# A change to a kernel

A Trainium2 kernel in raw Bass. Each change is traced through the code before it is run; then its result is given, and at the end why.

## The inputs

The reference program's inputs, by name, type and shape:

~~~text
x: float32 [2, 2048, 512]
ctx_1024: float32 [2, 77, 512]
L0_attn_W_in: float32 [1552, 512]
L0_attn_conv_w: float32 [1536, 4]
L0_attn_conv_b: float32 [1536]
L0_attn_A_param: float32 [16]
L0_attn_dt_bias: float32 [16]
L0_attn_W_out: float32 [512, 512]
L0_xattn_q_w: float32 [512, 512]
L0_xattn_q_b: float32 [512]
L0_xattn_k_w: float32 [512, 512]
L0_xattn_k_b: float32 [512]
L0_xattn_v_w: float32 [512, 512]
L0_xattn_v_b: float32 [512]
L0_xattn_o_w: float32 [512, 512]
L0_xattn_o_b: float32 [512]
L0_ffn_slot_query: float32 [1, 16, 512]
L0_ffn_d_Wq: float32 [512, 512]
L0_ffn_d_Wk: float32 [512, 512]
L0_ffn_d_Wv: float32 [512, 512]
L0_ffn_d_Wo: float32 [512, 512]
L0_ffn_d_bq: float32 [512]
L0_ffn_d_bk: float32 [512]
L0_ffn_d_bv: float32 [512]
L0_ffn_d_bo: float32 [512]
L0_ffn_c_Wq: float32 [512, 512]
L0_ffn_c_Wk: float32 [512, 512]
L0_ffn_c_Wv: float32 [512, 512]
L0_ffn_c_Wo: float32 [512, 512]
L0_ffn_c_bq: float32 [512]
L0_ffn_c_bk: float32 [512]
L0_ffn_c_bv: float32 [512]
L0_ffn_c_bo: float32 [512]
L0_ffn_e_ln_g: float32 [16, 512]
L0_ffn_e_ln_b: float32 [16, 512]
L0_ffn_e_W1: float32 [16, 512, 2048]
L0_ffn_e_b1: float32 [16, 2048]
L0_ffn_e_Wg: float32 [16, 512, 2048]
L0_ffn_e_bg: float32 [16, 2048]
L0_ffn_e_W2: float32 [16, 2048, 512]
L0_ffn_e_b2: float32 [16, 512]
~~~

## The kernel

This version passes the check below. Parts that the changes do not touch are left out, as marked.

~~~python
from contextlib import ExitStack
import concourse.bass as bass
import concourse.mybir as mybir
F32 = mybir.dt.float32
ALU = mybir.AluOpType
ACT = mybir.ActivationFunctionType
AX = mybir.AxisListType
P = 128
BATCH, SEQ, D = 2, 2048, 512
TOKENS = BATCH * SEQ
TILES = TOKENS // P
CHUNKS = SEQ // P
KC = D // P
HEADS = 16
HD = D // HEADS
HG = P // HD
GROUPS = HEADS // HG
# ... lines 18 to 22 left out
SLOTS = 16
SROWS = HEADS * SLOTS
SM = SROWS // P
# ... lines 26 to 28 left out
SCALE = float(HD) ** -0.5
NEG = -3.0e38
UNIT = 4096
UNITS = 6
FQ = F // 4
def broadcast(ap, shape):
    return ap.broadcast_to(shape)
BT = 2 * P
BLOCKS = SEQ // BT
# ... lines 38 to 44 stand in the diff
CONV0_AT = XT_AT - CT * BT
PROJ0_AT = CONV0_AT - CT * PROJ_W
CONV1_AT = PROJ0_AT - CT * BT
PROJ1_AT = CONV1_AT - CT * PROJ_W
class Stage:
    def __init__(self, nc, tag, arena=None, room=0, lends=False):
        self.nc, self.tag, self.stack, self.arena, self.room, self.used, self.taken, self.lends = nc, tag, ExitStack(), arena, room, 0, [], lends
    def __enter__(self):
        return self
    def __exit__(self, *a):
# ... lines 55 to 57 left out
        return self.stack.__exit__(*a)
    def sb(self, name, shape):
        size = 1
        for n in shape[1:]:
            size *= n
        if self.arena is not None and self.used + size <= self.room:
            flat = self.arena[0:shape[0], self.used:self.used + size]
            self.used += size
            return shaped(flat, shape)
        return self.stack.enter_context(self.nc.sbuf_tensor(f"{self.tag}_{name}", shape, F32))
    def banks(self, n=8):
        return [self.stack.enter_context(self.nc.psum_tensor(f"{self.tag}_bank{i}", [P, 512], F32)) for i in range(n)]
# ... lines 70 to 76 left out
ROWS = BATCH * SLOTS
# ... lines 78 to 85 left out
    def sb(self, shape):
        size = 1
        for n in shape[1:]:
            size *= n
        flat = self.space[0:shape[0], self.at:self.at + size]
        self.at += size
        assert self.at <= self.end
        return shaped(flat, shape)
def shaped(flat, shape):
    names = "abcd"[:len(shape) - 1]
    dims = dict(zip(names, shape[1:]))
    return flat.rearrange(f"p ({' '.join(names)}) -> p {' '.join(names)}", **dims)
def wait_later(eng, sem, value):
    if not isinstance(value, int) or value > 0:
        eng.wait_ge(sem, value)
# ... lines 101 to 110 stand in the diff
        pe.wait_ge(hold["xT_in"][b % 2], 16 * (b // 2 + 1))
    wait_later(pe, s["proj_out"], q - 1)
    for i, m in enumerate(PAIRS[q % NP]):
        for k in range(KC):
            last = nc.tensor.matmul(bank[:, i * BT:(i + 1) * BT], hold["win"][:, k, m * P:(m + 1) * P],
                                    hold["xT"][b % 2][:, k, :], start=(k == 0), stop=(k == KC - 1))
    last.then_inc(s["proj_done"], 1)
def take_pair(nc, act, hold, q, bank):
    s, b, taps, convb = hold["mix"], q // NP, hold["taps"], hold["convb"]
    m0 = PAIRS[q % NP][0]
    proj, conv = hold["proj"][b % 2], hold["conv"][b % 2]
    act.wait_ge(s["proj_done"], q + 1)
    if q >= 2 * NP:
        act.wait_ge(s["convCB"], cb_pairs(q - 2 * NP))
        act.wait_ge(s["y_done"], 2 * (b - 2) + 2)
    if b:
        act.wait_ge(s["proj_out"], q - NP + 1)
        nc.scalar.activation(proj[:, m0:m0 + 2, 0:HALO], hold["proj"][(b - 1) % 2][:, m0:m0 + 2, BT:BT + HALO], ACT.Copy).then_inc(s["halo_done"], 1)
    nc.scalar.activation(proj[:, m0:m0 + 2, HALO:], bank[:].rearrange("p (m t) -> p m t", m=2), ACT.Copy).then_inc(s["halo_done"], 1)
    for i in range(2):
        last = nc.scalar.activation(conv[:, m0 + i, :], bank[:, i * BT:(i + 1) * BT], ACT.Identity, bias=convb[:, m0 + i:m0 + i + 1], scale=taps[:, m0 + i, HALO:TAPS])
    last.then_inc(s["proj_out"], 1)
def halo_steps(q):
    return q + 1 + max(0, q + 1 - NP)
def weigh_taps(nc, act, hold, q):
    s, b, taps = hold["mix"], q // NP, hold["taps"]
    m0, n = PAIRS[q % NP][0], x_pairs(q)
    proj, product = hold["proj"][b % 2], hold["product"][(n - 1) % 2]
    act.wait_ge(s["halo_done"], halo_steps(q))
    wait_later(act, s["convX"], n - 2)
    if b == 0:
        act.wait_ge(s["halo_zeros"], 1)
    for k in range(HALO):
        for i in range(2):
            last = nc.scalar.activation(product[:, k, i, :], proj[:, m0 + i, k:k + BT], ACT.Copy, scale=taps[:, m0 + i, k:k + 1])
    last.then_inc(s["prod_done"], 1)
def add_taps(nc, pool, hold, q):
    s, b = hold["mix"], q // NP
    m0, n = PAIRS[q % NP][0], x_pairs(q)
    conv, product = hold["conv"][b % 2][:, m0:m0 + 2, :], hold["product"][(n - 1) % 2]
    pool.wait_ge(s["proj_out"], q + 1)
    pool.wait_ge(s["prod_done"], n)
    for k in range(HALO):
        if k:
            pool.wait_ge(s["convX_step"], 2 * (n - 1) + k)
        last = nc.gpsimd.tensor_tensor(conv, conv, product[:, k, :, :], ALU.add)
        last.then_inc(s["convX_step"] if k < HALO - 1 else s["convX"], 1)
def convolve(nc, dve, hold, q):
    s, b, taps = hold["mix"], q // NP, hold["taps"]
    m0, n = PAIRS[q % NP][0], cb_pairs(q)
    proj, conv = hold["proj"][b % 2], hold["conv"][b % 2]
    dve.wait_ge(s["proj_out"], q + 1)
    dve.wait_ge(s["halo_done"], halo_steps(q))
    if b == 0:
        dve.wait_ge(s["halo_zeros"], 1)
    for k in range(HALO):
        if k:
            dve.wait_ge(s["conv_step"], 2 * (n - 1) + k)
        for i in range(2):
            last = nc.vector.scalar_tensor_tensor(conv[:, m0 + i, :], proj[:, m0 + i, k:k + BT], taps[:, m0 + i, k:k + 1],
                                                  conv[:, m0 + i, :], ALU.mult, ALU.add)
        last.then_inc(s["conv_step"] if k < HALO - 1 else s["convCB"], 1)
def tables_stage(nc, io, hold):
    with Stage(nc, "tab", hold["arena"], PROJ0_AT, lends=True) as st:
        wdt = st.sb("wdt", [P, KC, HD])
# ... lines 176 to 179 left out
        zrelu = st.sb("zrelu", [P, BATCH, 512])
        zexp = zln = zabs
        arow = zrelu
# ... lines 183 to 197 left out
        wq, wkT = hold["q_w"], hold["o_w"]
        spare = Place(hold["space"], hold["rows_at"], hold["rows_at"] + 2048)
        ctxT = spare.sb([P, KC, BATCH * CTX])
        kb = st.sb("kb", [P, GROUPS])
        qb = st.sb("qb", [P, GROUPS])
# ... lines 203 to 217 stand in the diff
        def small_loads(act):
            act.wait_ge(s["zeros"], 3)
            for q in range(QB):
                act.dma_start(bias[HD * q:HD * q + HEADS, :], io["dt_bias"].rearrange("(h o) -> h o", o=1)).then_inc(s["small"], 16)
                act.dma_start(apar[HD * q:HD * q + HEADS, :], io["A_param"].rearrange("(h o) -> h o", o=1)).then_inc(s["small"], 16)
        SMALL_AP = 2 * QB * 16
        with nc.Block() as block:
            @block.sync
            def _(sp):
# ... lines 227 to 243 left out
                sp.wait_ge(s["zeros"], 1)
# ... lines 245 to 248 left out
                sp.dma_start(hold["convb"][:], io["conv_b"]).then_inc(s["taps_in"], 16)
                weights_in(wv, io["v_w"], s["vw_in"])
                token_rows(2)
                sp.dma_start(vb[:], broadcast(io["v_b"].rearrange("(o n) -> o n", o=1), [CTX, D])).then_inc(s["vb_in"], 16)
                for i in range(3, 2 * KC):
# ... lines 254 to 260 stand in the diff
                weights_in(wkT, io["d_WkT"], s["kT_in"])
                mixer_tokens(1)
                weights_in(hold["wout"], io["WoutT"], hold["mixer_in"])
                sp.wait_ge(s["rates_out"], 1)
                for b in range(BATCH):
                    for i in range(2):
# ... lines 267 to 270 left out
            def _(pool):
                nc.gpsimd.memset(wdt[:], 0.0).then_inc(s["zeros"], 1)
                nc.gpsimd.memset(bias[:], 0.0).then_inc(s["zeros"], 1)
                nc.gpsimd.memset(apar[:], 0.0).then_inc(s["zeros"], 1)
                nc.gpsimd.memset(hold["ident"][:], 0.0).then_inc(s["zeros"], 1)
                nc.gpsimd.memset(tri[:], 1.0).then_inc(s["zeros"], 1)
                nc.gpsimd.memset(ones[:], 1.0).then_inc(s["zeros"], 1)
                nc.gpsimd.memset(hold["mask"][:], 0.0).then_inc(s["zeros"], 1)
                pool.wait_ge(s["zeros"], 7)
                nc.gpsimd.affine_select(out=hold["ident"][:], in_=hold["ident"][:], compare_op=ALU.not_equal, fill=1.0, base=0,
                                        pattern=[[-1, P]], channel_multiplier=1).then_inc(s["consts"], 1)
                nc.gpsimd.affine_select(out=tri[:], in_=tri[:], compare_op=ALU.is_ge, fill=0.0, base=0,
                                        pattern=[[1, P]], channel_multiplier=-1).then_inc(s["consts"], 1)
# ... lines 284 to 294 stand in the diff
                    b, k = i // KC, i % KC
                    pe.wait_ge(blk_in[i % 3], 16 * (i // 3 + 1))
                    for q in range(QB):
                        last = nc.tensor.matmul(bank[b][HD * q:HD * (q + 1), :], wdt[:, k, :], xblk[i % 3][:, q * 512:(q + 1) * 512],
                                                start=(k == 0), stop=(k == KC - 1))
                    last.then_inc(s["blk_used"], 1)
                def keep_busy(n):
                    for i in range(n):
                        nc.tensor.matmul(bank[6][:, 0:P], hold["ident"][:], hold["ident"][:], start=True, stop=True)
# ... lines 304 to 317 left out
                def turn_steps(b):
                    pe.wait_ge(s["kbd_done"], 1)
                    pe.wait_ge(s["consts"], 2)
                    pe.wait_ge(s["a_ready"], 2 - b)
                    for sub in range(4):
                        last = nc.tensor.transpose(bank[2 + b][:, sub * P:(sub + 1) * P], arow[:, b, sub * P:(sub + 1) * P], hold["ident"][:])
                    last.then_inc(s["a_turned"], 1)
                def project(q):
                    pe.wait_ge(win_in[q // 2], 16)
                    project_pair(nc, pe, hold, q, PROJ[q % 2])
                pe.wait_ge(s["consts"], 1)
                keep_busy(6)
                keys()
                project(0)
# ... lines 332 to 339 left out
                project(1)
# ... lines 341 to 343 left out
                project(2)
# ... lines 345 to 348 left out
                nc.tensor.matmul(bank[1][:], ones[:], atok[:], start=True, stop=True).then_inc(s["sums1"], 1)
                project(3)
                pe.wait_ge(s["exp_ready"], 1)
                pe.wait_ge(s["cum_ready"], 1)
                nc.tensor.matmul(bank[0][:], tri[:], neg[:], start=True, stop=True)
                nc.tensor.matmul(bank[1][:], ones[:], neg[:], start=True, stop=True).then_inc(s["sums2"], 1)
# ... lines 355 to 366 stand in the diff
                    for i in range(2):
                        last = nc.tensor.transpose(RATES[:, (2 * b + i) * P:(2 * b + i + 1) * P], rate[:, b, i * 8:(i + 1) * 8, :], hold["ident"][:])
                last.then_inc(s["rates_turned"], 1)
                pe.wait_ge(s["kT_in"], 16)
                pe.wait_ge(s["sq_ready"], 1)
                pe.wait_ge(s["norm_steps"], 1)
                for k in range(KC):
                    for g in range(GROUPS):
                        last = nc.tensor.matmul(M1[k][:, g * HG * SLOTS:(g + 1) * HG * SLOTS], wkT[:, g, k * P:(k + 1) * P],
                                                sqbd[:, g, :, :], start=True, stop=True)
                    last.then_inc(s["m1_ready"], 1)
                pe.wait_ge(s["rates_out"], 1)
                for g in range(GROUPS):
                    half = (g % 2) * HG * SLOTS
# ... lines 381 to 393 stand in the diff
                for b in range(BATCH):
                    act.wait_ge(s["blk_used"], KC * (b + 1))
                    nc.scalar.activation(zabs[:, b, :], bank[b][:], ACT.Abs, bias=bias[:]).then_inc(s["softplus"], 1)
                    act.wait_ge(s["softplus"], 2 * b + 1)
                    nc.scalar.activation(zexp[:, b, :], zabs[:, b, :], ACT.Exp, scale=-1.0).then_inc(s["softplus"], 1)
                    if b == 0:
                        take(1)
                for b in (1, 0):
                    act.wait_ge(s["softplus"], 2 * b + 2)
                    nc.scalar.activation(zln[:, b, :], zexp[:, b, :], ACT.Ln, bias=1.0).then_inc(s["logs"], 1)
                take(2)
                act.wait_ge(s["cum_ready"], 1)
                nc.scalar.activation(neg[:], cum[:], ACT.Exp, scale=-1.0).then_inc(s["exp_ready"], 1)
# ... lines 407 to 414 stand in the diff
                    act.wait_ge(s["m1_ready"], k + 1)
                    nc.scalar.activation(hold["m1"][:, k, :], M1[k][:, 0:SROWS], ACT.Copy).then_inc(s["m1_done"], 1)
            def running_sums(dve, sums, carry, out, first, before):
                def flat(x):
                    return x[:].rearrange("p b h c -> p (b h c)")
# ... lines 420 to 423 left out
                nc.vector.memset(carry[:, :, :, 0], 0.0).then_inc(s["carry_steps"], 1)
                dve.wait_ge(s["carry_steps"], first + 2)
                return nc.vector.tensor_tensor(flat(out), sums, flat(carry), ALU.add)
            @block.vector
            def _(dve):
# ... lines 429 to 434 stand in the diff
                for i in range(GROUPS // 2):
                    gs = slice(2 * i, 2 * i + 2)
                    last = nc.vector.tensor_tensor(hold["k"][:, :, gs, :].rearrange("p b g s -> p g b s"),
                                                   bank[2 + i][:].rearrange("p (g r) -> p g r", g=2)[:, :, 0:BATCH * CTX].rearrange("p g (b s) -> p g b s", b=BATCH),
                                                   broadcast(kb[:, gs].unsqueeze(2).unsqueeze(3), [P, 2, BATCH, CTX]), ALU.add)
                last.then_inc(s["kbd_done"], 1)
# ... lines 441 to 444 left out
                for b in range(BATCH):
                    dve.wait_ge(s["softplus"], 2 * b + 1)
                    nc.vector.tensor_scalar(zrelu[:, b, :], bank[b][:], bias[:], 0.0, ALU.add, ALU.max).then_inc(s["dt_steps"], 1)
                    dve.wait_ge(s["dt_steps"], 2 * b + 1)
                    nc.vector.tensor_scalar(zrelu[:, b, :], zrelu[:, b, :], apar[:], None, ALU.mult).then_inc(s["dt_steps"], 1)
                dve.wait_ge(s["dt_steps"], 2 * BATCH)
                for i, b in enumerate((1, 0)):
                    dve.wait_ge(s["logs"], i + 1)
                    nc.vector.scalar_tensor_tensor(arow[:, b, :], zln[:, b, :], apar[:], zrelu[:, b, :], ALU.mult, ALU.add).then_inc(s["a_ready"], 1)
# ... lines 454 to 459 left out
                convolve(nc, dve, hold, NX)
# ... lines 461 to 471 left out
                nc.vector.tensor_tensor(rate[:, 1, :, :].rearrange("p c (h g) -> p c g h", g=GROUPS), by_head(pos[:, 0, :, :]),
                                        by_head(rnorm[:]), ALU.mult).then_inc(s["tables_done"], 1)
                dve.wait_ge(s["q_ready"], 1)
                for h in range(HG):
                    r = slice(h * HD, (h + 1) * HD)
# ... lines 477 to 484 stand in the diff
MAGIC = 0x5F3759DF
def norm_stats(nc, sem, x, stats):
    for i in range(len(x)):
        last = nc.vector.bn_stats(stats[:, i, 0:6], x[i])
    last.then_inc(sem, 1)
# ... lines 490 to 495 left out
        last = nc.vector.bn_aggr(stats[:, i, 6:8], stats[:, i, 0:6])
# ... lines 497 to 509 left out
        last = nc.vector.scalar_tensor_tensor(y, t, 1.5, y, ALU.add, ALU.mult)
# ... lines 511 to 538 left out
        last = nc.vector.tensor_scalar(out[i], x[i], stats[:, i, 6:7], stats[:, i, 9:10], ALU.subtract, ALU.mult)
    return last
def mixer_parts(nc, io, hold, st):
# ... lines 542 to 544 left out
    scores = st.sb("scores", [P, HG, GROUPS, P])
# ... lines 546 to 552 left out
    bank, SC = hold["banks"], hold["score_banks"]
    PROJ, BTURN, XTURN, SCORE = bank[0:2], bank[2], bank[3], [SC[:, i, :] for i in range(4)]
# ... lines 555 to 559 left out
    rate_v = io["rates"].rearrange("(c h n) t -> c h n t", c=CHUNKS, h=HG)
    LAST = CHUNKS - 1
    LAST_PAIR = BLOCKS * NP - 1
    def load_turned(sp, b):
        sp.wait_ge(s["proj_done"], NP * (b - 1))
        sp.dma_start(hold["xT"][b % 2][:], io["xT"][:, b * BT:(b + 1) * BT].rearrange("(k p) n -> p k n", p=P)).then_inc(xT_in[b % 2], 16)
    def load_rates(sp, c):
        wait_later(sp, s["yT_done"], 2 * (c - 1))
        for h in range(HG):
            sp.dma_start(rateT[c % 2][h * HD:(h + 1) * HD, :, :], broadcast(rate_v[c, h].unsqueeze(0), [HD, BATCH * GROUPS, P])).then_inc(rate_in[c % 2], 16)
# ... lines 570 to 574 left out
        sp.dma_start(x1_v[c * P:(c + 1) * P, :, :], x1[c % 2][:]).then_inc(x1_stored[c % 2], 16)
    def outputs(c):
        return OUT if c < LAST else LAST_OUT
    def project(pe, q):
        if q <= LAST_PAIR:
            project_pair(nc, pe, hold, q, PROJ[q % 2])
# ... lines 581 to 593 stand in the diff
        last.then_inc(s["x_turned"], 1)
    def score(pe, c):
        at, conv = (c % 2) * P, hold["conv"][c // 2 % 2]
        wait_later(pe, s["res_done"], 2 * c)
        for g in range(GROUPS):
            for h in range(HG):
                r = slice(h * HD, (h + 1) * HD)
# ... lines 601 to 608 left out
    def weigh_steps(pe, c):
# ... lines 610 to 614 left out
        pe.wait_ge(s["scores_masked"], HG * c + HG)
        for g in range(GROUPS):
            for h in range(HG):
                hh = g * HG + h
                last = nc.tensor.matmul(Y[h * HD:(h + 1) * HD, g * P:(g + 1) * P], xs[:, hh * HD:(hh + 1) * HD], scores[:, h, g, :],
# ... lines 620 to 627 left out
    def take_b(act, c):
        act.wait_ge(s["b_turned"], c + 1)
        wait_later(act, s["state_done"], c)
        nc.scalar.activation(btok[:], BTURN[:], ACT.Copy).then_inc(s["btok_done"], 1)
    def take(act, q):
        if q <= LAST_PAIR:
            take_pair(nc, act, hold, q, PROJ[q % 2])
            if q % NP < NX:
                weigh_taps(nc, act, hold, q)
# ... lines 637 to 643 left out
    def weigh_x(dve, c):
        dve.wait_ge(s["x_turned"], c + 1)
        wait_later(dve, s["y_done"], c)
        nc.vector.tensor_tensor(xs[:].rearrange("p (h d) -> p h d", h=HEADS), XTURN[:].rearrange("p (h d) -> p h d", h=HEADS),
                                broadcast(hold["decay"][:, c, :].unsqueeze(2), [P, HEADS, HD]), ALU.mult).then_inc(s["xs_done"], 1)
    def mask_scores(dve, c):
        dve.wait_ge(s["scores_done"], c + 1)
        for h in range(HG):
            nc.vector.tensor_tensor(scores[:, h, :, :], SCORE[h].rearrange("p (g l) -> p g l", g=GROUPS),
                                    broadcast(hold["tri"][:].unsqueeze(1), [P, GROUPS, P]), ALU.mult).then_inc(s["scores_masked"], 1)
    def advance_state(dve, c):
        dve.wait_ge(s["y_done"], c + 1)
        dve.wait_ge(s["state_done"], c + 1)
        for h in range(HG):
            r = slice(h * HD, (h + 1) * HD)
            last = nc.vector.tensor_tensor(state[r, :, r], STATE[r, :].rearrange("p (g q) -> p g q", g=GROUPS)[:, :, r], state[r, :, r], ALU.add)
        last.then_inc(s["state_added"], 1)
    def rate_outputs(dve, c):
        dve.wait_ge(s["y_done"], c + 1)
        dve.wait_ge(rate_in[c % 2], 16 * HG * (c // 2 + 1))
# ... lines 664 to 680 left out
    return dict(load_turned=load_turned, load_rates=load_rates, load_residual=load_residual, store=store, project=project, turn=turn, score=score,
                add_to_state=add_to_state, weigh_steps=weigh_steps, project_out=project_out, take_b=take_b, take=take, normalise=normalise,
                weigh_x=weigh_x, mask_scores=mask_scores, advance_state=advance_state, rate_outputs=rate_outputs, residual=residual, norm=norm,
                state=state, x1_stored=x1_stored, last_pair=LAST_PAIR)
def ring_turn(n):
    return n - sum(at < n for at in EXTRA_AT)
# ... lines 687 to 703 left out
        sp.dma_start(dst.rearrange("p (q n) -> p q n", q=2), src.rearrange("o p q n -> (o p) q n")).then_inc(arrived, 16)
MIXER_OVER = 7
LATE_ROWS = {1: CHUNKS - 2, 2: CHUNKS - 1}
LATE_STORES = {2: CHUNKS - 2, 3: CHUNKS - 1}
SLOT_WEIGHTS = {4: ("dwv", "d_Wv"), 5: ("dwo", "d_Wo")}
# ... lines 709 to 716 stand in the diff
            combine = combine_parts(nc, io, hold, ct)
            cross_rows(nc, io, hold, ring, ring_in, st, first, slots, combine)
def cross_rows(nc, io, hold, ring, ring_in, st, first, slots, combine):
    wq, wo, qbias = hold["q_w"], hold["o_w"], hold["qbias"]
    space = hold["space"]
    b = Place(space, B_AT + UNIT // 2, C_AT)
# ... lines 723 to 744 left out
    SC, (TO, AV, TOK, SLOT) = hold["score_banks"], hold["banks"]
    mix = hold["mix"]
    scores = SC[:, :, 0:HG * CTX].rearrange("p i (h s) -> p i h s", s=CTX)
    probs = pr[:].rearrange("p (i h) s -> p i h s", i=HG)
    s = st.sems("ob_in", "zeros", "mix_turned", "x1T_done", "q_done", "qT_done", "sc_done", "masked", "top_done", "shifted", "exp_done",
# ... lines 750 to 764 left out
    def turn_x1(pe, t, u, half):
# ... lines 766 to 770 left out
        for k in range(KC):
            last = nc.tensor.transpose(TOK[:, k * P:(k + 1) * P], x1[u][:, k * P:(k + 1) * P], hold["ident"][:])
        last.then_inc(s["mix_turned"], 1)
    def queries(pe, t):
# ... lines 775 to 777 left out
        for g in range(GROUPS):
            for k in range(KC):
                last = nc.tensor.matmul(AV[:, g * P:(g + 1) * P], wq[:, k, g * P:(g + 1) * P], x1T[:, k, :],
                                        start=(k == 0), stop=(k == KC - 1))
        last.then_inc(s["q_done"], 1)
    def score(pe, t, b):
        pe.wait_ge(s["qT_done"], t + 1)
        if isinstance(t, int) and t == 0:
            pe.wait_ge(mix["scores_masked"], HG * CHUNKS)
        wait_later(pe, s["prT_done"], HG * t)
        for g in range(GROUPS):
            for h in range(HG):
                r = slice(h * HD, (h + 1) * HD)
                last = nc.tensor.matmul(SC[:, h, g * CTX:(g + 1) * CTX], qT[r, g, :], hold["k"][r, b, g, :], start=True, stop=True)
        last.then_inc(s["sc_done"], 1)
    def turn_probs(pe, t):
        pe.wait_ge(s["normed"], t + 1)
        for g in range(GROUPS):
            for h in range(HG):
                last = nc.tensor.transpose(SC[0:CTX, g, h * P:(h + 1) * P], pr[:, h * GROUPS + g, :], hold["ident"][:])
            last.then_inc(s["pr_turned"], 1)
    def weigh_values(pe, t, b):
        pe.wait_ge(s["qT_done"], min(t + 2, TILES) if isinstance(t, int) else t + 2)
        for g in range(GROUPS):
            pe.wait_ge(s["prT_done"], GROUPS * t + g + 1)
            for i in range(HG):
                h, r = g * HG + i, i * HD
                last = nc.tensor.matmul(AV[r:r + HD, g * P:(g + 1) * P], hold["v"][:, b, h * HD:(h + 1) * HD], prT[:, h, :],
# ... lines 806 to 823 left out
    def turn_x2(pe, t, u):
# ... lines 825 to 828 left out
        for k in range(KC):
            last = nc.tensor.transpose(out[:, k * P:(k + 1) * P], x2[u][:, k * P:(k + 1) * P], hold["ident"][:])
# ... lines 831 to 839 left out
    def turn_slots(pe, t):
        pe.wait_ge(s["slot_exp"], t + 1)
        wait_later(pe, s["sp_prT_done"], t)
        for m in range(SM):
            last = nc.tensor.transpose(slot_bank(t)[:, SROWS + m * P:SROWS + (m + 1) * P], sp_pr[:, m, :], hold["ident"][:])
# ... lines 845 to 847 left out
        for m, to in enumerate((TOK, TO)):
# ... lines 849 to 855 left out
    def take_x1T(act, t):
        act.wait_ge(s["mix_turned"], t + 1)
        wait_later(act, s["q_done"], t)
        nc.scalar.activation(x1T[:].rearrange("p k t -> p (k t)"), TOK[:], ACT.Copy).then_inc(s["x1T_done"], 1)
# ... lines 860 to 862 left out
    def take_x2T(act, t, u, half):
# ... lines 864 to 866 left out
        nc.scalar.activation(x2T[u][:].rearrange("p k t -> p (k t)"), turned_bank(t), ACT.Copy).then_inc(s["x2T_done"], 1)
# ... lines 868 to 878 left out
    def take_probsT(act, t):
        wait_later(act, s["av_done"], t)
        for g in range(GROUPS):
            act.wait_ge(s["pr_turned"], GROUPS * t + g + 1)
            nc.scalar.activation(prT[:, g * HG:(g + 1) * HG, :].rearrange("p h t -> p (h t)"), SC[0:CTX, g, :], ACT.Copy).then_inc(s["prT_done"], 1)
# ... lines 884 to 888 left out
    def take_slotsT(act, t):
        act.wait_ge(s["slot_turned"], t + 1)
        wait_later(act, s["z_done"], 2 * t)
        nc.scalar.activation(sp_prT[:], slot_bank(t)[:, SROWS:2 * SROWS], ACT.Copy).then_inc(s["sp_prT_done"], 1)
    def take_yT(act, t):
        act.wait_ge(s["av_done"], t + 1)
        wait_later(act, s["o_done"], t)
        nc.scalar.activation(yT[:].rearrange("p k t -> p (k t)"), AV[:], ACT.Copy).then_inc(s["yT_done"], 1)
    def take_scores(dve, t, causal):
        src = scores
        dve.wait_ge(s["sc_done"], t + 1)
        wait_later(dve, s["pr_turned"], HG * t)
        if causal:
            nc.vector.tensor_tensor(probs, src, broadcast(hold["mask"][:].unsqueeze(1).unsqueeze(2), [P, HG, GROUPS, CTX]), ALU.add).then_inc(s["masked"], 1)
            src = probs
            dve.wait_ge(s["masked"], 1 if t == 0 else 2)
        nc.vector.tensor_reduce(top[:].rearrange("p (i h) -> p i h", i=HG), src, AX.X, ALU.max).then_inc(s["top_done"], 1)
        dve.wait_ge(s["top_done"], t + 1)
        nc.vector.tensor_tensor(probs, src, broadcast(top[:].rearrange("p (i h) -> p i h", i=HG).unsqueeze(3), [P, HG, GROUPS, CTX]),
# ... lines 908 to 913 left out
    def slot_maxima(dve, t, b):
# ... lines 915 to 917 left out
        first = 3 * t
        nc.vector.tensor_reduce(tile_top[:], slot_bank(t)[:, 0:SROWS].rearrange("p (m t) -> p m t", m=SM), AX.X, ALU.max).then_inc(s["slot_step"], 1)
# ... lines 920 to 928 left out
    def denominators(dve, t):
        dve.wait_ge(s["exp_done"], t + 1)
        nc.vector.tensor_reduce(den[:], pr[:], AX.X, ALU.add).then_inc(s["den_done"], 1)
# ... lines 932 to 934 left out
    def slot_sums(dve, t, b):
        st_sum = hold["sum"][:, b, :]
# ... lines 937 to 944 left out
    def add_tokens(dve, t, b):
        if isinstance(t, int) and t == 0:
            dve.wait_ge(s["zeros"], 1)
# ... lines 948 to 983 left out
    with nc.Block() as block:
# ... lines 985 to 1026 left out
            sp.wait_ge(s["res_done"], TILES)
            slots["fetch_biases"](sp)
            store_x2(sp, LAST, 1)
            store_x2T(sp, LAST, 1)
            slots["stream"](sp)
            combine["feed"](sp)
# ... lines 1033 to 1039 stand in the diff
                first["score"](pe, c)
                first["project"](pe, q)
                first["add_to_state"](pe, c)
                first["weigh_steps"](pe, c)
                first["project"](pe, q + 1)
                first["project_out"](pe, c)
                first["project"](pe, q + 2)
# ... lines 1047 to 1097 left out
        def _(act):
            first["take"](act, NP)
            for c in range(END):
                q = 3 * c + NP + 1
                first["take_b"](act, c)
                first["take"](act, q)
                if c == END - 2:
                    first["take"](act, q + 1)
                if c:
                    first["normalise"](act, c - 1)
                if c != END - 2:
                    first["take"](act, q + 1)
                first["take"](act, q + 2)
# ... lines 1111 to 1153 left out
        def _(dve):
            nc.vector.memset(hold["top"][:], NEG)
            nc.vector.memset(hold["sum"][:], 0.0)
            dve.wait_ge(mix["zeros"], 1)
            def taps(q):
                if q <= MAIN and q % NP >= NX:
                    convolve(nc, dve, hold, q)
            for c in range(END):
                q = 3 * c + NP + 1
# ... lines 1163 to 1228 left out
        def _(pool):
            nc.gpsimd.memset(first["state"][:], 0.0).then_inc(mix["zeros"], 1)
            for q in range(NP, MAIN + 1):
                if q % NP < NX:
                    add_taps(nc, pool, hold, q)
# ... lines 1234 to 1236 left out
            def step(t, u, half, seq):
# ... lines 1238 to 1240 left out
                if isinstance(t, int) and t == 0:
                    pool.wait_ge(mix["res_done"], BATCH * CHUNKS)
                    nc.gpsimd.memset(hold["z"][:], 0.0).then_inc(s["zeros"], 1)
# ... lines 1244 to 1253 left out
def expert_parts(nc, io, hold, ring, ring_in, st):
# ... lines 1255 to 1262 left out
    aoT = d.sb([P, GROUPS, BATCH, SLOTS])
    o = d.sb([P, P])
    hT = d.sb([P, KC, ROWS])
    fold = d.sb([P, ROWS])
# ... lines 1267 to 1277 left out
    hold["kb2"] = d.sb([P, BATCH, GROUPS, HG * SLOTS])
# ... lines 1279 to 1295 left out
    kbd = shaped(gu[:], [P, GROUPS, BATCH, HG, SLOTS])
    vbd = shaped(guT[:].rearrange("p i r -> p (i r)"), [P, GROUPS, BATCH, HG, SLOTS])
    TO, AV, TOK, SLOT = hold["banks"]
    bank = hold["all_banks"] = [hold["score_banks"][:, i, :] for i in range(4)] + [AV, SLOT, TOK, TO]
    AO, WO = bank[5], bank[1]
    slot_w_in = hold["slot_w_in"]
    s = st.sems("dbv_in", "rows_in", "small_w_in", "kv_w_in", "cwq_in", "cwo_in", "zeros", "consts", "rsum_done", "zn_done", "shares_done",
# ... lines 1303 to 1334 left out
    def expert(pe, e, u, half):
        first = isinstance(e, int) and e == 0
# ... lines 1337 to 1357 left out
        for i in range(4):
            last = nc.tensor.transpose(bank[2][:, i * P:(i + 1) * P], gu[:].rearrange("r (p i) -> r i p", i=4)[:, i, :], hold["ident"][:])
# ... lines 1360 to 1452 left out
    def spread_bias(pool):
        pool.wait_ge(s["dbv_in"], 16)
        nc.gpsimd.tensor_copy(dbvb[:], broadcast(dbv[:].unsqueeze(2), [P, GROUPS, ROWS])).then_inc(s["zeros"], 1)
    def constants(pool):
        nc.gpsimd.memset(pick[:], 0.0).then_inc(s["zeros"], 1)
        nc.gpsimd.memset(fold[:], 0.0).then_inc(s["zeros"], 1)
        nc.gpsimd.memset(even[:], 0.0).then_inc(s["zeros"], 1)
        nc.gpsimd.memset(quarter[:], 0.0).then_inc(s["zeros"], 1)
        pool.wait_ge(s["zeros"], 5)
        q4 = quarter[:].rearrange("p q (b r) -> p q b r", b=BATCH)
        nc.gpsimd.affine_select(out=q4, in_=q4, compare_op=ALU.not_equal, fill=1.0, base=0,
                                pattern=[[-1, 4], [0, BATCH], [-4, SLOTS]], channel_multiplier=1).then_inc(s["consts"], 1)
        p4 = pick[:].rearrange("p e (b r) -> p e b r", b=BATCH)
        nc.gpsimd.affine_select(out=p4, in_=p4, compare_op=ALU.not_equal, fill=1.0, base=0,
                                pattern=[[1, EXPERTS], [0, BATCH], [-1, SLOTS]], channel_multiplier=0).then_inc(s["consts"], 1)
        for q in range(4):
            if q:
                pool.wait_ge(s["consts"], 2 * q + 2)
            nc.gpsimd.affine_select(out=fold[:], in_=fold[:], compare_op=ALU.not_equal, fill=1.0, base=-q * ROWS,
                                    pattern=[[-1, ROWS]], channel_multiplier=1).then_inc(s["consts"], 1)
            nc.gpsimd.affine_select(out=even[:], in_=even[:], compare_op=ALU.not_equal, fill=0.25, base=-q * ROWS,
                                    pattern=[[0, 4], [-1, ROWS]], channel_multiplier=1).then_inc(s["consts"], 1)
    def clear(pool):
        pool.wait_ge(s["small_w_in"], 4 * 16)
        nc.gpsimd.tensor_copy(cbqb[:], broadcast(cbq[:].unsqueeze(2), [P, GROUPS, P])).then_inc(s["zeros"], 1)
        wait_done(pool, EXPERTS)
        nc.gpsimd.memset(kbd[:], 0.0).then_inc(s["zeros"], 1)
        nc.gpsimd.memset(vbd[:], 0.0).then_inc(s["zeros"], 1)
    def keep_busy(pe, n, into=2):
        for i in range(n):
            nc.tensor.matmul(bank[into][:, 0:P], hold["ident"][:], hold["ident"][:], start=True, stop=True)
    def turn_tokens(pe, b):
        for m in range(SM):
            i = b * SM + m
            pe.wait_ge(s["zn_done"], i + 1)
            for k in range(KC):
                last = nc.tensor.transpose(bank[i][:, k * P:(k + 1) * P], hold["z"][:, b, m, k * P:(k + 1) * P], hold["ident"][:])
            last.then_inc(s["slots_pe"], 1)
    def attend(pe, b, groups):
        half = HG * SLOTS
# ... lines 1493 to 1504 left out
    def output_bias(pe):
        pe.wait_ge(slot_w_in, 2 * 16)
        pe.wait_ge(s["zeros"], 1)
# ... lines 1508 to 1511 left out
    def multiply(pe):
# ... lines 1513 to 1520 left out
        for i in range(2):
            keep_busy(pe, 4)
            pe.wait_ge(s["ln_step"], (2, 4)[i])
            if i == 0:
                pe.wait_ge(s["consts"], 10)
# ... lines 1526 to 1528 left out
        nc.tensor.transpose(bank[6][:, 0:KC * ROWS], h, hold["ident"][:]).then_inc(s["slots_pe"], 1)
        experts(pe, lambda e, u, half: expert(pe, e, u, half))
        nc.tensor.matmul(bank[5][:, 0:KC * ROWS], o[:], hold["ident"][:], start=True, stop=False, skip_group_check=True)
        keep_busy(pe, 2)
        pe.wait_ge(s["tail_dve"], Y4_DONE)
        for k in range(KC):
            last = nc.tensor.matmul(bank[5][:, k * ROWS:(k + 1) * ROWS], y4.rearrange("r (j k) -> r k j", k=KC)[:, k, :], fold[:],
# ... lines 1536 to 1545 left out
        for src, bk, ready, count in ((k4, bank[4], s["tail_act"], K4_OUT), (v4, bank[5], s["tail_dve"], V4_OUT)):
            pe.wait_ge(ready, count)
            for g in range(GROUPS):
                last = nc.tensor.matmul(bk[:, g * ROWS:(g + 1) * ROWS], src[:, g * P:(g + 1) * P], fold[:], start=True, stop=True)
# ... lines 1550 to 1557 left out
        pe.wait_ge(s["zeros"], 6)
# ... lines 1559 to 1562 left out
    def value_outputs(pe):
        pe.wait_ge(s["cwo_in"], 16)
        pe.wait_ge(s["tail_dve"], VBD_DONE)
        half = HG * SLOTS
# ... lines 1567 to 1574 left out
    def own_rows(hh):
        r = slice(hh * HD, (hh + 1) * HD)
        return r, AO[r, :].rearrange("p (gb h q) -> p gb h q", h=HG, q=SLOTS)[:, :, hh, :].rearrange("p (g b) q -> p g b q", g=GROUPS)
    def take_tokens(act, b):
        for m in range(SM - b):
            act.wait_ge(s["slots_pe"], b * SM + m + 1)
            nc.scalar.activation(znT[:, :, b, m * P:(m + 1) * P], bank[b * SM + m][:].rearrange("p (k r) -> p k r", k=KC),
                                 ACT.Copy).then_inc(s["znT_done"], 1)
    def activate_all(act):
        act.wait_ge(s["slots_pe"], AO_DONE)
        for hh in (2, 3):
            r, src = own_rows(hh)
            last = nc.scalar.activation(aoT[r, :, :, :], src, ACT.Copy)
# ... lines 1588 to 1590 left out
        nc.scalar.activation(k4[:], bank[6][:], ACT.Copy).then_inc(s["tail_act"], 1)
        for k in range(KC):
            act.wait_ge(s["tail_pe"], M2_DONE + k + 1)
            nc.scalar.activation(hold["m2"][:, :, k, :].rearrange("p b (g r) -> p g b r", g=GROUPS),
                                 bank[k][:].rearrange("p (g b r) -> p g b r", g=GROUPS, b=BATCH), ACT.Copy).then_inc(s["tail_act"], 1)
        act.wait_ge(s["tail_pe"], KB_DONE)
        nc.scalar.activation(hold["kb2"][:].rearrange("p b g r -> p g b r"), bank[6][:].rearrange("p (g b r) -> p g b r", g=GROUPS, b=BATCH),
                             ACT.Copy, scale=SCALE).then_inc(s["tail_act"], 1)
    def invert_sums(dve, b):
        nc.vector.reciprocal(rsum[:, b, :], hold["sum"][:, b, :]).then_inc(s["rsum_done"], 1)
# ... lines 1601 to 1617 left out
    def normalise(dve):
# ... lines 1619 to 1627 left out
        dve.wait_ge(s["consts"], 10)
# ... lines 1629 to 1677 left out
        dve.wait_ge(s["zeros"], 8)
        for src, dst, bias_, ready in ((bank[4], kbd, cbk, K_DONE), (bank[5], vbd, cbv, V_DONE)):
            dve.wait_ge(s["tail_pe"], ready)
            for hh in range(HG):
                r = slice(hh * HD, (hh + 1) * HD)
                last = nc.vector.tensor_tensor(dst[r, :, :, hh, :], src[r, 0:GROUPS * ROWS].rearrange("p (g b q) -> p g b q", g=GROUPS, b=BATCH),
                                               broadcast(bias_[r, :].unsqueeze(2).unsqueeze(3), [HD, GROUPS, BATCH, SLOTS]), ALU.add)
# ... lines 1685 to 1701 left out
def combine_parts(nc, io, hold, st):
# ... lines 1703 to 1715 left out
    bank = hold["all_banks"]
# ... lines 1717 to 1739 left out
    def turn(pe, i, u):
        pe.wait_ge(s["normed"], i + 1)
        wait_later(pe, s["prT_done"], i - 1)
        for j in range(T2):
            for m in range(SM):
                at = (j * SM + m) * P
                last = nc.tensor.transpose(TURNED[u][:, at:at + P], pr[u][:, j, m * P:(m + 1) * P], hold["ident"][:])
# ... lines 1747 to 1754 left out
    def take_scores(dve, i, u, b):
# ... lines 1756 to 1761 left out
        nc.vector.tensor_reduce(top[u][:], sc[u][:].rearrange("p t (h q) -> p (t h) q", q=SLOTS), AX.X, ALU.max).then_inc(s["top_done"], 1)
    def denominators(dve, i, u):
        dve.wait_ge(s["exp_done"], i + 1)
        nc.vector.tensor_reduce(den[:], pr[u][:].rearrange("p t (h q) -> p (t h) q", q=SLOTS), AX.X, ALU.add).then_inc(s["den_done"], 1)
# ... lines 1766 to 1787 left out
    def take_turned(act, i, u):
        act.wait_ge(s["pr_turned"], i + 1)
        wait_later(act, s["o_done"], T2 * (i - 1))
        nc.scalar.activation(prT[u][:].rearrange("p t m r -> p (t m r)"), TURNED[u][:], ACT.Copy).then_inc(s["prT_done"], 1)
# ... lines 1792 to 1797 left out
    def softmax_shift(pool, i, u):
        pool.wait_ge(s["top_done"], i + 1)
        wait_later(pool, s["pr_turned"], i - 1)
        nc.gpsimd.tensor_tensor(pr[u][:].rearrange("p t (h q) -> p (t h) q", q=SLOTS), sc[u][:].rearrange("p t (h q) -> p (t h) q", q=SLOTS),
                                broadcast(top[u][:].unsqueeze(2), [P, T2 * HEADS, SLOTS]), ALU.subtract).then_inc(s["shifted"], 1)
    def softmax_norm(pool, i, u):
        pool.wait_ge(s["rden_done"], i + 1)
        nc.gpsimd.tensor_tensor(pr[u][:].rearrange("p t (h q) -> p (t h) q", q=SLOTS), pr[u][:].rearrange("p t (h q) -> p (t h) q", q=SLOTS),
                                broadcast(rden[u][:].unsqueeze(2), [P, T2 * HEADS, SLOTS]), ALU.mult).then_inc(s["normed"], 1)
# ... lines 1807 to 1900 left out
def decoder_layer(nc, io):
    with Stage(nc, "all") as keep:
        ring = keep.sb("ring", [P, UNITS, UNIT])
        ring_in = [nc.alloc_semaphore(f"ring_in{i}") for i in range(UNITS)]
        hold = dict(
            arena=ring[:].rearrange("p u n -> p (u n)"),
            ident=keep.sb("ident", [P, P]),
# ... lines 1908 to 1910 left out
            sum=keep.sb("sum", [P, BATCH, SM]),
# ... lines 1912 to 1927 left out
        with Stage(nc, "att") as att:
# ... lines 1929 to 1940 left out
            with Stage(nc, "mxw") as mxw:
# ... lines 1942 to 1947 left out
                hold["decay"] = a.sb([P, CHUNKS, HEADS])
                hold["xT"] = [shaped(hold["arena"][:, XT_AT + i * KC * BT:XT_AT + (i + 1) * KC * BT], [P, KC, BT]) for i in range(2)]
                hold["conv"] = [shaped(hold["arena"][:, at:at + CT * BT], [P, CT, BT]) for at in (CONV0_AT, CONV1_AT)]
                hold["proj"] = [shaped(hold["arena"][:, at:at + CT * PROJ_W], [P, CT, PROJ_W]) for at in (PROJ0_AT, PROJ1_AT)]
                hold["product"] = [w[:].rearrange("p k n -> p (k n)")[:, 0:HALO * 2 * BT].rearrange("p (k m t) -> p k m t", k=HALO, m=2) for w in (hold["dwv"], hold["dwo"])]
# ... lines 1953 to 1958 stand in the diff
          "q_w": "L0_xattn_q_w", "q_b": "L0_xattn_q_b", "k_w": "L0_xattn_k_w", "k_b": "L0_xattn_k_b", "v_w": "L0_xattn_v_w",
          "v_b": "L0_xattn_v_b", "o_w": "L0_xattn_o_w", "o_b": "L0_xattn_o_b"}
for _n in ("d_Wq", "d_Wv", "d_Wo", "d_bq", "d_bk", "d_bv", "c_Wk", "c_Wv", "c_Wo", "c_bq", "c_bk", "c_bv", "c_bo",
           "e_W1", "e_b1", "e_Wg", "e_bg", "e_W2"):
    INPUTS[_n] = "L0_ffn_" + _n
def kernel(**inputs):
# ... lines 1965 to 1974 left out
    slot = np.asarray(inputs["L0_ffn_slot_query"]).reshape(SLOTS, D)
    rows = [slot] + [np.broadcast_to(np.asarray(inputs["L0_ffn_" + n]), (SLOTS, D)) for n in ("d_bo", "e_ln_g", "e_ln_b")] + [np.asarray(inputs["L0_ffn_e_b2"]).reshape(SLOTS, D)]
    rows = np.stack([np.tile(r.reshape(1, SLOTS, P, 4), (BATCH, 1, 1, 1)).transpose(3, 0, 1, 2).reshape(P, P) for r in rows], axis=1)
    arrays["slot_rows"] = np.ascontiguousarray(rows)
    arrays["slotT"] = np.ascontiguousarray(slot.T)
# ... lines 1980 to 1985 left out
    io = {name: nc.dram_tensor(f"in_{name}", a.shape, F32, kind="ExternalInput").ap() for name, a in arrays.items()}
# ... lines 1987 to 1994 left out
~~~

## The check

Each version is built for the chip and then run in the instruction-level simulator with its race detector on. The run must end, and the outputs must be finite and agree with the reference within bounds. A version can fail by a data race, a semaphore race, a deadlock, NaN or inf, wrong values, a read of memory that it has not written, or a refusal by the build. The simulator fills memory that was never written with NaN and refuses most reads of bytes that still belong to an earlier tile.

## Change 1, to the kernel above

~~~diff
--- before.py
+++ after.py
@@ -38,7 +38,7 @@
 PAIRS = ((8, 9), (10, 11), (0, 1), (2, 3), (4, 5), (6, 7))
 NP = len(PAIRS)
 NX = 2
-NCB = NP - NX
+POOL_FIRST = (3, 4)
 PROJ_W = HALO + BT
 ARENA = UNITS * UNIT
 XT_AT = ARENA - 2 * KC * BT
@@ -101,10 +101,12 @@
 MIXER_SEMS = ("zeros", "halo_zeros", "proj_done", "proj_out", "halo_done", "tap_done", "conv_step", "convCB", "prod_done", "convX_step", "convX",
               "b_turned", "btok_done", "x_turned", "xs_done", "scores_done", "scores_masked", "state_done",
               "state_added", "y_done", "yT_done", "out_done", "res_done", "ln_step", "stats_done", "x1_done")
+def on_pool(q):
+    return q % NP < NX or q in POOL_FIRST
 def cb_pairs(q):
-    return NCB * (q // NP) + max(0, q % NP - NX + 1)
+    return sum(not on_pool(i) for i in range(q + 1))
 def x_pairs(q):
-    return NX * (q // NP) + min(q % NP + 1, NX)
+    return sum(on_pool(i) for i in range(q + 1))
 def project_pair(nc, pe, hold, q, bank):
     s, b = hold["mix"], q // NP
     if q % NP == 0:
@@ -203,15 +205,18 @@
         bk = st.sb("bk", [P, GROUPS])
         vb = st.sb("vb", [CTX, D])
         vtok = hold["v"]
-        slotT = st.sb("slotT", [P, KC, SLOTS])
+        slotT = st.sb("slotT", [P, KC, HD])
+        fold = st.sb("fold", [P, SLOTS])
+        q_parts = zrelu[:, 0, :]
         sqbd = spare.sb([P, GROUPS, HG, SLOTS])
-        bank = st.banks()
+        proj, turns = hold["banks"][0:2], hold["banks"][2:4]
+        bank = [hold["score_banks"][:, i, :] for i in range(4)] + [b[:] for b in turns + proj]
         PROJ, RATES = bank[6:8], bank[5]
         M1, KBIAS = (bank[0], bank[1], bank[3], bank[4]), bank[5]
         s = st.sems("consts", "zeros", "small", "wdt_in", "ctx_in", "kb_in", "kw_in", "vw_in", "qw_in", "kT_in", "vb_in", "slot_in", "taps_in", "blk_used",
                     "dt_ready", "softplus", "logs", "dt_steps", "a_ready", "a_turned", "atok_ready", "cum_ready", "exp_ready",
                     "sums1", "sums2", "carry_steps", "norm_steps", "tables_ready", "tables_done", "rates_turned", "rates_out", "rates_stored", "k_ready", "v_ready", "vtok_ready",
-                    "q_ready", "sq_ready", "m1_ready", "kbias_ready", "kbd_done", "m1_done")
+                    "q_parted", "q_taken", "fold_ready", "q_ready", "sq_ready", "m1_ready", "kbias_ready", "kbd_done", "m1_done")
         blk_in = [st.sem(f"blk_in{i}") for i in range(3)]
         win_in = [st.sem(f"win_in{i}") for i in range(3)]
         QB = SEQ // 512
@@ -254,7 +259,8 @@
                     token_rows(i)
                 projection_weights(1)
                 projection_weights(2)
-                sp.dma_start(slotT[:], io["slotT"].rearrange("(k p) n -> p k n", p=P)).then_inc(s["slot_in"], 16)
+                sp.wait_ge(s["zeros"], 9)
+                sp.dma_start(slotT[:, :, 0:SLOTS], io["slotT"].rearrange("(k p) n -> p k n", p=P)).then_inc(s["slot_in"], 16)
                 for dst, src in ((qb, io["d_bq"]), (bk, io["d_bk"])):
                     sp.dma_start(dst[:], src).then_inc(s["slot_in"], 16)
                 weights_in(wq, io["d_Wq"], s["qw_in"])
@@ -284,11 +290,13 @@
                 nc.gpsimd.affine_select(out=hold["mask"][:], in_=hold["mask"][:], compare_op=ALU.is_ge, fill=NEG, base=0,
                                         pattern=[[-1, CTX]], channel_multiplier=1).then_inc(s["consts"], 1)
                 nc.gpsimd.memset(sqbd[:], 0.0).then_inc(s["zeros"], 1)
+                nc.gpsimd.memset(slotT[:], 0.0).then_inc(s["zeros"], 1)
                 nc.gpsimd.memset(hold["proj"][0][:, :, 0:HALO], 0.0).then_inc(hold["mix"]["halo_zeros"], 1)
                 pool.wait_ge(s["consts"], 2)
                 nc.gpsimd.tensor_copy(hold["tri"][:], tri[:]).then_inc(s["consts"], 1)
-                for q in range(NX):
-                    add_taps(nc, pool, hold, q)
+                for q in range(NP):
+                    if on_pool(q):
+                        add_taps(nc, pool, hold, q)
             @block.tensor
             def _(pe):
                 def step_sizes(i):
@@ -355,12 +363,15 @@
                 project(4)
                 pe.wait_ge(s["qw_in"], 16)
                 pe.wait_ge(s["slot_in"], 3 * 16)
+                for k in range(KC):
+                    last = nc.tensor.matmul(bank[3][k * HD:(k + 1) * HD, :], slotT[:, k, :], wq[:, k, :], start=True, stop=True)
+                last.then_inc(s["q_parted"], 1)
+                project(5)
+                pe.wait_ge(s["fold_ready"], 1)
+                pe.wait_ge(s["q_taken"], 1)
                 for g in range(GROUPS):
-                    for k in range(KC):
-                        last = nc.tensor.matmul(bank[2][:, g * SLOTS:(g + 1) * SLOTS], wq[:, k, g * P:(g + 1) * P], slotT[:, k, :],
-                                                start=(k == 0), stop=(k == KC - 1))
+                    last = nc.tensor.matmul(bank[2][:, g * SLOTS:(g + 1) * SLOTS], q_parts[:, g * P:(g + 1) * P], fold[:], start=True, stop=True)
                 last.then_inc(s["q_ready"], 1)
-                project(5)
                 pe.wait_ge(s["tables_done"], BATCH)
                 pe.wait_ge(s["vtok_ready"], BATCH)
                 for b in range(BATCH):
@@ -381,13 +392,14 @@
                     last = nc.tensor.matmul(KBIAS[half:half + HG * SLOTS, g // 2:g // 2 + 1], sqbd[:, g, :, :], bk[:, g:g + 1],
                                             start=True, stop=True)
                 last.then_inc(s["kbias_ready"], 1)
+                project_pair(nc, pe, hold, NP, PROJ[0])
             @block.scalar
             def _(act):
                 small_loads(act)
                 act.wait_ge(s["small"], SMALL_AP)
                 def take(q):
                     take_pair(nc, act, hold, q, PROJ[q % 2])
-                    if q < NX:
+                    if on_pool(q):
                         weigh_taps(nc, act, hold, q)
                 act.wait_ge(s["taps_in"], 2 * 16)
                 take(0)
@@ -407,8 +419,11 @@
                 nc.scalar.activation(pos[:], cum[:], ACT.Exp).then_inc(s["exp_ready"], 1)
                 act.wait_ge(s["exp_ready"], 1)
                 nc.scalar.activation(hold["decay"][:], neg[:, 0, :, :].rearrange("p h c -> p c h"), ACT.Copy).then_inc(s["tables_ready"], 1)
-                for q in range(3, NP):
-                    take(q)
+                take(3)
+                take(4)
+                act.wait_ge(s["q_parted"], 1)
+                nc.scalar.activation(q_parts, bank[3][:], ACT.Copy).then_inc(s["q_taken"], 1)
+                take(5)
                 act.wait_ge(s["rates_turned"], 1)
                 nc.scalar.activation(rateT[:].rearrange("p i t -> p (i t)"), RATES[:], ACT.Copy).then_inc(s["rates_out"], 1)
                 for k in range(KC):
@@ -429,6 +444,8 @@
                 nc.vector.memset(within[:], 1.0).then_inc(s["carry_steps"], 1)
                 dve.wait_ge(s["carry_steps"], 1)
                 nc.vector.memset(within[:, :, :, 0], 0.0).then_inc(s["carry_steps"], 1)
+                dve.wait_ge(s["consts"], 1)
+                nc.vector.tensor_reduce(fold[:], hold["ident"][:].rearrange("p (k j) -> p j k", k=KC)[:, 0:SLOTS, :], AX.X, ALU.add).then_inc(s["fold_ready"], 1)
                 dve.wait_ge(s["small"], SMALL_AP)
                 dve.wait_ge(s["kb_in"], 16)
                 dve.wait_ge(s["k_ready"], 1)
@@ -477,8 +494,7 @@
                     last = nc.vector.tensor_tensor(sqbd[r, :, h, :], bank[2][r, 0:GROUPS * SLOTS].rearrange("p (g q) -> p g q", g=GROUPS),
                                                    broadcast(qb[r, :].unsqueeze(2), [HD, GROUPS, SLOTS]), ALU.add)
                 last.then_inc(s["sq_ready"], 1)
-                for q in range(NX + 1, NP):
-                    convolve(nc, dve, hold, q)
+                convolve(nc, dve, hold, NP - 1)
                 dve.wait_ge(s["kbias_ready"], 1)
                 nc.vector.tensor_scalar(hold["kbias"][:], KBIAS[:, 0:SM], SCALE, None, ALU.mult).then_inc(s["tables_done"], 1)
 LN_STEPS = 14
@@ -581,13 +597,13 @@
     def turn(pe, c):
         b, at = c // 2, (c % 2) * P
         conv = hold["conv"][b % 2]
-        pe.wait_ge(s["convCB"], NCB * (b + 1))
+        pe.wait_ge(s["convCB"], cb_pairs(NP * (b + 1) - 1))
         wait_later(pe, s["state_added"], c)
         if c < LAST:
             for g in range(GROUPS):
                 last = nc.tensor.transpose(BTURN[:, g * P:(g + 1) * P], conv[:, 4 + g, at:at + P], hold["ident"][:])
             last.then_inc(s["b_turned"], 1)
-        pe.wait_ge(s["convX"], NX * (b + 1))
+        pe.wait_ge(s["convX"], x_pairs(NP * (b + 1) - 1))
         wait_later(pe, s["yT_done"], 2 * c)
         for g in range(GROUPS):
             last = nc.tensor.transpose(XTURN[:, g * P:(g + 1) * P], conv[:, 8 + g, at:at + P], hold["ident"][:])
@@ -709,8 +725,6 @@
 FIRST_UNITS = {6: 0, 7: 1, CHUNKS - 2: 2, CHUNKS - 1: 3, CHUNKS: 4, CHUNKS + 1: 5}
 def tokens_stage(nc, io, hold, ring, ring_in):
     with Stage(nc, "mix", hold["arena"], PROJ1_AT) as mt:
-        hold["banks"] = mt.banks(4)
-        hold["score_banks"] = mt.stack.enter_context(nc.psum_tensor("mix_scores", [P, HG, 512], F32))
         first = mixer_parts(nc, io, hold, mt)
         with Stage(nc, "crs") as st, Stage(nc, "exp") as et, Stage(nc, "cmb") as ct:
             slots = expert_parts(nc, io, hold, ring, ring_in, et)
@@ -1033,7 +1047,6 @@
         @block.tensor
         def _(pe):
             pe.wait_ge(mix["zeros"], 1)
-            first["project"](pe, NP)
             for c in range(END):
                 q = 3 * c + NP + 1
                 first["turn"](pe, c)
@@ -1953,6 +1966,8 @@
                 hold["xT_in"] = mxw.pair("xT_in")
                 hold["mixer_in"] = mxw.sem("mixer_in")
                 hold["mix"] = mxw.sems(*MIXER_SEMS)
+                hold["banks"] = mxw.banks(4)
+                hold["score_banks"] = mxw.stack.enter_context(nc.psum_tensor("mix_scores", [P, HG, 512], F32))
                 tables_stage(nc, io, hold)
                 tokens_stage(nc, io, hold, ring, ring_in)
 INPUTS = {"conv_w": "L0_attn_conv_w", "conv_b": "L0_attn_conv_b", "A_param": "L0_attn_A_param", "dt_bias": "L0_attn_dt_bias",
~~~

### Trace

1. Hunks in order.
 - Constants: `NCB` goes and `POOL_FIRST = (3, 4)` comes.
 - `on_pool`, `cb_pairs` and `x_pairs` become counting sums that feed `convCB`, `conv_step`, `convX`, `convX_step` and `prod_done`.
 - Tables buffers: `slotT` widens to [P,4,32], `fold` is [P,16], and `q_parts` aliases `zrelu[:, 0, :]`. Banks come from `hold`, with three new semaphores.
 - Sync: a wait for `zeros` 9 before the `slotT` load.
 - Pool: `slotT` memset; `add_taps` for 0, 1, 3, 4.
 - PE: the slot query is split into parts in `bank[3]` plus a fold into `bank[2]`; `project(5)` moves; pair `NP` is projected at the end.
 - ACT: `take` by `on_pool`; a copy into `q_parts`.
 - DVE: a `fold` reduce; only `convolve(NP - 1)` remains at the end.
 - `turn`: new counts. Tokens stage: bank allocation and `first["project"](pe, NP)` leave. `decoder_layer`: banks are allocated in `mxw`.

2. Counts. x_pairs gives q=0:1, 1:2, 2:2, 3:3, 4:4, 5:4, 6:5, 7:6. cb_pairs gives q=2:1, 5:2, 8:3, 11:6. Pool in tables runs 0, 1, 3, 4 (n=1..4), then 6, 7, 12 and so on in tokens. DVE runs 2, 5, then 8..11. For q>=6 `on_pool` equals `q % NP < NX`, which the tokens loops still use. `convX_step` rises by two per pair, so waits of 2(n-1)+k match; `conv_step` does the same. No printed line still names `NCB`.

3. Product slots. `weigh_taps(3)` has n=3, slot 0, and waits for `convX` 1; `weigh_taps(4)` has slot 1 and waits for 2; q=6 has slot 0 and waits for 3. Each names the previous user of its slot. With b=0 the halo waits are 4 and 5 and each `take` adds one, so they are reachable.

4. Reuse of proj and conv two blocks later. At q=15, `cb_pairs(3)` is 1, which does not cover pair 3. Is that pair covered otherwise? `y_done` >= 2 follows `turn(1)`, which waits for `convX` 4, so Pool and the ACT products it consumed are done. Pair 4 closes likewise; q=17 waits for `cb_pairs(5)` = 2, the DVE pair.

5. Who makes the B channels of block 0? `PAIRS[4]` is (4, 5) and now Pool's. In `turn(0)`, PE waits for `convCB` 2 and transposes `conv[:, 4 + g, ...]` before its wait for `convX` 4. Those two lines alone do not order Pool's `add_taps(4)`. The suspicion is settled if the two blocks are ordered. Pool's adds stand in the tables `nc.Block()`, the transposes in the tokens one. The printed code already depends on that boundary: the tables arena runs up to `PROJ0_AT` and covers conv[1] and proj[1], which tokens fills. If Pool, ACT and DVE are finished at the boundary, the adds are finished too. For b>=1, pairs 2..5 of a block are DVE's and `convCB` covers them. `score` reads C channels after `turn`, hence after the `convX` wait as well.

6. Bank mapping. Tables 0..3 are the score banks, 4 and 5 are `hold["banks"][2:4]`, 6 and 7 are `[0:2]`: eight in all, and tables no longer takes its own eight. Slices of `AP` views serve `bank[:]` and `rearrange`. The bank lifetime now spans both stages in `mxw`.

7. The slot query. Each of four matmuls writes 32 partitions at 0, 32, 64, 96 of `bank[3]`, 512 fp32 columns, K=128; one column tile each, one bank, all 128 partitions written. `fold[p, j]` sums `ident[p, 32k + j]` over k, so it is one where p mod 32 is j, j<16. The fold matmul then sums the four k parts per slot, equal to the old accumulation. Rows 16..31 are finite zeros from the `slotT` memset.

8. `slotT` memset against DMA: `zeros` increments are wdt, bias, apar, ident, tri, ones, mask, `sqbd`, `slotT`, exactly 9. The Pool work before them waits on nothing from sync past this point, so no cycle.

9. `q_parts` overwrites `arow` of batch 0. Its PE readers are the `turn_steps` transposes, earlier on PE; the Trainium skill's TensorE page says matmuls complete in program order, so `q_parted` implies those reads ended. DVE wrote it before `a_ready`. Whether another table aliases `zrelu` is among the left-out lines.

10. `bank[3]` was last the `turn_steps` output of batch 1, copied to `atok`; PE has already multiplied by the whole `atok`, whose ready wait is left out. Later `M1[2]` writes it after `q_taken`. `bank[2]` is read by DVE after `q_ready`, and M1 does not use it.

11. Deadlock walk. PE: `project(4)` (`proj_out` 3), parts, `project(5)` (`proj_out` 4), then `fold_ready` and `q_taken`. ACT: `take(3)`, `take(4)`, copy, `take(5)`. `take(4)` needs `convX` 2 from pairs 0 and 1, which Pool adds freely. `q_taken` precedes `take(5)`, and `project(5)` needs only `take(3)`. DVE's reduce needs `consts` 1 from Pool. No cycle is found.

12. The moved projection. Pair 6 waits for `xT_in[1]` 16, fed by `mixer_tokens(1)` on sync, and `proj_out` 5, so PROJ[0] has been emptied by `take(4)`. It writes `hold["banks"][0]`, the bank that tokens uses for even q; `take(6)` waits for `proj_done` 7. Tokens goes on with q=7 in bank 1. `load_turned(2)` replaces xT[0] after `proj_done` 6, which still holds.

13. The new shapes add about 80 floats per partition, and the reduce is plain fp32 in SBUF on VectorE. Left-out weight loads into `dwv`/`dwo` may carry their own `convX` count; that is not visible.

14. No fault follows from the printed lines. The riskiest access is the block 0 transpose of channels 4 and 5 before the `convX` wait, closed by the boundary between the two `nc.Block()` regions that the tables arena already needs. The forecast is a pass, with residual doubt about unseen aliases and that ordering.

Verdict before the run: it passes the check (chance of passing: 77 in 100).

### Result

The version passed the check. It also gave the right result on a Trainium2 chip.

## Why change 1 passed

A near version read memory that it had not written, or went out of bounds:

~~~text
RuntimeError: Attempt to read data for psum tensor mix_bank2 (id: 12) accessed memory that's potentially conflicting with
  - tab_bank6 (line 69, 
~~~

From that version to this one:

~~~diff
--- before.py
+++ after.py
@@ -210,5 +210,6 @@
         q_parts = zrelu[:, 0, :]
         sqbd = spare.sb([P, GROUPS, HG, SLOTS])
-        bank = st.banks()
+        proj, turns = hold["banks"][0:2], hold["banks"][2:4]
+        bank = [hold["score_banks"][:, i, :] for i in range(4)] + [b[:] for b in turns + proj]
         PROJ, RATES = bank[6:8], bank[5]
         M1, KBIAS = (bank[0], bank[1], bank[3], bank[4]), bank[5]
@@ -725,7 +726,4 @@
 def tokens_stage(nc, io, hold, ring, ring_in):
     with Stage(nc, "mix", hold["arena"], PROJ1_AT) as mt:
-        hold["score_banks"] = mt.stack.enter_context(nc.psum_tensor("mix_scores", [P, HG, 512], F32))
-        b_turn, x_turn, *proj = mt.banks(4)
-        hold["banks"] = proj + [b_turn, x_turn]
         first = mixer_parts(nc, io, hold, mt)
         with Stage(nc, "crs") as st, Stage(nc, "exp") as et, Stage(nc, "cmb") as ct:
@@ -1969,4 +1967,6 @@
                 hold["mixer_in"] = mxw.sem("mixer_in")
                 hold["mix"] = mxw.sems(*MIXER_SEMS)
+                hold["banks"] = mxw.banks(4)
+                hold["score_banks"] = mxw.stack.enter_context(nc.psum_tensor("mix_scores", [P, HG, 512], F32))
                 tables_stage(nc, io, hold)
                 tokens_stage(nc, io, hold, ring, ring_in)
~~~

The riskiest move is the projection of pair `NP`. `project_pair(nc, pe, hold, NP, PROJ[0])` now ends the tables stage, while its consumer `first["take"](act, NP)` stands in the tokens stage. The result must stay in PSUM across the stage change. In the kernel before, both projection and take were in tokens, on the same `mix` bank.

It holds because `mxw` allocates `hold["banks"]` once, outside both stages. Tables builds `bank` as four score banks, then `turns + proj`, so `PROJ[0]` is `bank[6]`, which is `hold["banks"][0]`. Tokens takes `PROJ` from `bank[0:2]`, so an even `q` names that same tensor.

The near version kept `st.banks()` in tables and made `mt.banks(4)` in tokens. There `b_turn, x_turn, *proj` makes `proj[0]` the tensor `mix_bank2`, while the write went to `tab_bank6`. The message names exactly these two: a read of `mix_bank2` hits memory that may belong to `tab_bank6`. The unpacking order likely put both on one physical bank, so the chip might have read the right bytes (not run). The deciding rule, stated in the check's description and shown by the message, is that the simulator refuses most reads of bytes that still belong to another tensor.

The trace in hindsight. Steps 6 and 12 decided it: the banks are allocated in `mxw`, and the early projection "writes `hold["banks"][0]`, the bank that tokens uses for even q". None of the steps fails. The recount agrees: `zeros` 9, `cb_pairs(5)` 2, `x_pairs(5)` 4, `proj_out` 5, shapes grown by 64 + 16 floats. Step 14 named the block 0 transpose rather than the PSUM handover as the riskiest access. Steps 9 and 10 rest partly on left-out lines, since the `turn_steps` calls and the `atok` wait are not printed, and step 13 leaves the `dwv`/`dwo` loads open. The pass settles these doubts for the simulator, and the chip run gave the right result.

To carry over. When a PSUM write moves into an earlier stage than its reader, check that both name one tensor allocated outside both stages; landing on the same physical bank does not satisfy the checker.
